# A change to a kernel

A Trainium2 kernel in raw Bass. Each change is traced through the code before it is run; then its result is given, and at the end why.

## The inputs

From the reference program:

~~~python
kernel_name = 'mk_adaln_d2_jaxref_r8_2a34aa'
~~~

The reference program's inputs, by name, type and shape:

~~~text
L0_attn_x: float32 [4, 512, 128]
L0_attn_W_qkv: float32 [128, 384]
L0_attn_W_out: float32 [128, 128]
L0_ffn_w_router: float32 [128, 8]
L0_ffn_w1: float32 [8, 128, 512]
L0_ffn_b1: float32 [8, 512]
L0_ffn_w2: float32 [8, 512, 128]
L0_ffn_b2: float32 [8, 128]
L0_c: float32 [4, 128]
L0_wmod: float32 [128, 768]
L1_attn_Wqkv: float32 [128, 384]
L1_attn_Wproj: float32 [128, 128]
L1_attn_lambda_q1: float32 [64]
L1_attn_lambda_k1: float32 [64]
L1_attn_lambda_q2: float32 [64]
L1_attn_lambda_k2: float32 [64]
L1_ffn_gate_w: float32 [8, 128]
L1_ffn_w1: float32 [8, 448, 128]
L1_ffn_w2: float32 [8, 128, 448]
L1_ffn_w3: float32 [8, 448, 128]
L1_c: float32 [4, 128]
L1_wmod: float32 [128, 768]
~~~

## The kernel

This version passes the check below. Parts that the changes do not touch are left out, as marked.

~~~python
import math
from contextlib import ExitStack
import numpy as np
import concourse.bass as bass
from concourse import mybir
F32 = mybir.dt.float32
BF16 = mybir.dt.bfloat16
I32 = mybir.dt.int32
ALU = mybir.AluOpType
ACT = mybir.ActivationFunctionType
AX = mybir.AxisListType
P = 128
B, T, D = 4, 512, 128
NI = T // P
NT = B * NI
H0, HD = 16, 8
E = 8
F0, F1 = 512, 448
EPS = 1e-5
SHIFT_A, SCALE_A, GATE_A, SHIFT_B, SCALE_B, GATE_B = range(6)
class Chain:
    def __init__(self, eng, sem, base=0):
        self.eng, self.sem, self.base, self.n = eng, sem, base, 0
    def step(self, ins):
        self.n += 1
        ins.then_inc(self.sem, 1)
    def wait(self):
        self.eng.wait_ge(self.sem, self.base + self.n)
    def link(self, ins):
        self.step(ins)
        self.wait()
# ... lines 32 to 40 stand in the diff
    ang = np.arange(T, dtype=np.float32)[:, None] * inv[None, :]
    ang = np.concatenate([ang, ang], axis=1)
    sign = np.array([-1.0] * (HD // 2) + [1.0] * (HD // 2), np.float32)
    cos, sin = np.cos(ang).astype(np.float32), (np.sin(ang) * sign).astype(np.float32)
    tok = np.stack([cos.reshape(P, NI, HD), sin.reshape(P, NI, HD)], axis=1)
    scale = np.float32(HD ** -0.5)
    feat = [np.tile((t * scale).reshape(P, NI, HD).transpose(2, 1, 0).reshape(HD, T), (H0, 1)) for t in (cos, sin)]
    return tok.astype(np.float32), np.stack(feat, axis=1).astype(np.float32)
def phase_setup_and_attention0(nc, dram, sb, ps, sem):
    x_sb, mod = sb["x"], sb["mod"]
    PS = ps
    with ExitStack() as ctx:
        def buf(name, shape, dt=F32):
            return ctx.enter_context(nc.sbuf_tensor(name, shape, dt))
        def semaphore(name):
            return taken(nc, sb, name)
# ... lines 57 to 90 left out
        x_in = [semaphore(f"x_in{b}") for b in range(B)]
        mod_in, mod1_in, attn_in, const_in = (semaphore(n) for n in ("mod_in", "mod1_in", "attn_in", "const_in"))
        squares_in, small_in = semaphore("squares_in"), semaphore("small_in")
        dve, pool = semaphore("dve_a"), semaphore("pool_a")
        silu_done, silu_spread, mod_mm, mod_raw, mod_ready = (semaphore(n) for n in (
            "silu_done", "silu_spread", "mod_mm", "mod_raw", "mod_ready"))
        var_ready, rstd_ready, h_ready, ht_mm, ht_ready = (semaphore(n) for n in (
            "var_ready", "rstd_ready", "h_ready", "ht_mm", "ht_ready"))
        q_mm, q_prod, q_rot, q_min, q_exp, qf_ready = (semaphore(n) for n in (
            "q_mm", "q_prod", "q_rot", "q_min", "q_exp", "qf_ready"))
        k_mm, k_prod, k_rot, k_min, k_exp, kf_ready, v_ready = (semaphore(n) for n in (
            "k_mm", "k_prod", "k_rot", "k_min", "k_exp", "kf_ready", "v_ready"))
        kv_mm, bd_ready, nd_mm, o_ready, ot_mm, ot_ready, out_mm, x_ready, ones_ready = (semaphore(n) for n in (
            "kv_mm", "bd_ready", "nd_mm", "o_ready", "ot_mm", "ot_ready", "out_mm", "x_ready", "ones_ready"))
        block = ctx.enter_context(nc.Block())
        @block.sync
        def _(sp):
            sp.dma_start(c_t[:], dram["c_t"]).then_inc(mod_in, 16)
            sp.dma_start(wmod[:, 0, :], dram["wmod"][:, 0, :]).then_inc(mod_in, 16)
            for b in range(B):
                sp.dma_start(x_sb[:, b * NI:(b + 1) * NI, :],
                             dram["x"][b].rearrange("(p i) d -> p i d", i=NI)).then_inc(x_in[b], 16)
            sp.dma_start(wmod[:, 1, :], dram["wmod"][:, 1, :]).then_inc(mod1_in, 16)
            sp.dma_start(sb["ident"][:], dram["ident"]).then_inc(const_in, 16)
            sp.dma_start(wq[:], dram["wq"]).then_inc(attn_in, 16)
            sp.dma_start(wkv[:], dram["wkv"]).then_inc(attn_in, 16)
            sp.dma_start(rope_f[:], dram["rope_f"]).then_inc(attn_in, 16)
            sp.dma_start(rope_t[:], dram["rope_t"]).then_inc(attn_in, 16)
            sp.dma_start(bdmask[:], dram["bdmask"]).then_inc(attn_in, 16)
            sp.dma_start(wo[:], dram["wo0"]).then_inc(attn_in, 16)
            sp.dma_start(squares_f[:], dram["squares"]).then_inc(squares_in, 16)
            for name in ("falling", "table", "router", "homes", "spare"):
                sp.dma_start(sb[name][:], dram[name]).then_inc(small_in, 16)
            sp.wait_ge(small_in, 5 * 16)
        @block.gpsimd
        def _(gp):
            nc.gpsimd.memset(v_one[:, :, :, D:], 1.0).then_inc(ones_ready, 1)
            nc.gpsimd.memset(sb["minus_half"][:], -0.5).then_inc(pool, 1)
            gp.wait_ge(pool, 1)
            for b in range(B):
                gp.wait_ge(var_ready, b + 1)
                nc.gpsimd.tensor_tensor(rstd[:, b * NI:(b + 1) * NI], veps[:, b * NI:(b + 1) * NI],
                                        sb["minus_half"][:, 0:NI], ALU.pow).then_inc(rstd_ready, 1)
            for b in range(B):
                gp.wait_ge(q_prod, 2 * b + 2)
                nc.gpsimd.tensor_tensor(qr[:, b, :], qc[:, b, :], qs[:, b, :], ALU.add).then_inc(q_rot, 1)
                gp.wait_ge(k_prod, 2 * b + 2)
                nc.gpsimd.tensor_tensor(kr[:, b], kc[:, b], ks[:, b], ALU.add).then_inc(k_rot, 1)
        @block.vector
        def _(ve):
# ... lines 141 to 162 left out
            for b in range(B):
# ... lines 164 to 170 left out
                nc.vector.tensor_scalar(veps[:, b * NI:(b + 1) * NI], mv[:, b * NI:(b + 1) * NI, 1], EPS, None,
                                        ALU.add).then_inc(var_ready, 1)
# ... lines 173 to 185 left out
            for b in range(B):
# ... lines 187 to 190 left out
                for n, dst in enumerate((kc, ks)):
                    nc.vector.tensor_tensor(
                        dst[:, b].rearrange("p i (h d) -> p i h d", d=HD),
                        PS[:, 2:2 + NI, n * D:(n + 1) * D].rearrange("p i (h d) -> p i h d", d=HD),
                        rope_t[:, n].unsqueeze(2).to_broadcast([P, NI, H0, HD]), ALU.mult).then_inc(k_prod, 1)
            ve.wait_ge(squares_in, 16)
            ch.link(nc.vector.tensor_copy(sb["squares"][:], squares_f[:]))
# ... lines 198 to 202 left out
            for b in range(B):
                ve.wait_ge(k_exp, b + 1)
                nc.vector.scalar_tensor_tensor(k_feat[:, b], kr[:, b], 0.0, ke[:, b], ALU.max, ALU.add).then_inc(kf_ready, 1)
                ve.wait_ge(q_exp, b + 1)
                nc.vector.scalar_tensor_tensor(q_feat[:, b], qr[:, b], 0.0, qe[:, b], ALU.max, ALU.add).then_inc(qf_ready, 1)
# ... lines 208 to 210 left out
            for b in range(B):
# ... lines 212 to 215 left out
                nc.vector.tensor_tensor(o[:, b].rearrange("p i (h d) -> p i h d", d=HD),
                                        nd[:, :, 0:D].rearrange("p i (h d) -> p i h d", d=HD),
                                        rden[:, b].unsqueeze(3).to_broadcast([P, NI, H0, HD]), ALU.mult).then_inc(o_ready, 1)
            for b in range(B):
# ... lines 220 to 223 left out
                nc.vector.tensor_tensor(xb, xb, upd[:, b], ALU.add).then_inc(x_ready, 1)
            ve.wait_ge(x_ready, B)
        @block.scalar
        def _(ac):
            ac.wait_ge(mod_in, 2 * 16)
            nc.scalar.activation(silu_c[:, 0, :], c_t[:, 0, :], ACT.Silu).then_inc(silu_done, 1)
            nc.scalar.activation(silu_c[:, 1, :], c_t[:, 1, :], ACT.Silu).then_inc(silu_done, 1)
            def evacuate_mod(layer, banks):
                for b in range(B):
                    b0 = banks + 2 * (b % 2)
                    flat = mod[:, layer, b].rearrange("p a d -> p (a d)")
                    ac.wait_ge(mod_mm, B * layer + b + 1)
                    nc.scalar.copy(flat[:, 0:4 * D], PS[:, b0, :]).then_inc(mod_raw, 1)
                    nc.scalar.copy(flat[:, 4 * D:], PS[:, b0 + 1, 0:2 * D]).then_inc(mod_raw, 1)
            evacuate_mod(0, 0)
            evacuate_mod(1, 0)
            for b in range(B):
                ac.wait_ge(ht_mm, b + 1)
                nc.scalar.copy(h_t[:, b, :], PS[:, 6 + b % 2, :]).then_inc(ht_ready, 1)
            ac.wait_ge(ones_ready, 1)
            for b in range(B):
                ac.wait_ge(k_mm, b + 1)
                ac.wait_ge(k_prod, 2 * b + 2)
                nc.scalar.copy(v_one[:, b, :, 0:D], PS[:, 2:2 + NI, 2 * D:3 * D]).then_inc(v_ready, 1)
            for b in range(B):
                ac.wait_ge(k_min, b + 1)
                nc.scalar.activation(ke[:, b], km[:, b], ACT.Exp).then_inc(k_exp, 1)
                ac.wait_ge(q_min, b + 1)
                nc.scalar.activation(qe[:, b], qm[:, b], ACT.Exp).then_inc(q_exp, 1)
            for b in range(B):
                ac.wait_ge(ot_mm, b + 1)
                nc.scalar.copy(o_t[:, b, :], PS[:, 4 + b % 2, :]).then_inc(ot_ready, 1)
        @block.tensor
        def _(pe):
            def mod_products(layer, banks):
                for b in range(B):
                    if b >= 2:
                        pe.wait_ge(mod_raw, 2 * (B * layer + b - 1))
                    b0 = banks + 2 * (b % 2)
# ... lines 263 to 335 left out
def phase_experts(nc, dram, sb, ps, layer):
# ... lines 337 to 339 left out
    S = most_tiles(K)
    x_sb, mod, PS, ident = sb["x"], sb["mod"], ps, sb["ident"]
    h_rows, back_rows = dram["h_rows"], dram["back_rows"]
    L = f"{layer}"
    with ExitStack() as ctx:
        def buf(name, shape, dt=F32):
            return ctx.enter_context(nc.sbuf_tensor(name + L, shape, dt))
        def semaphore(name):
            return taken(nc, sb, name + L)
# ... lines 349 to 368 left out
        base = buf("f_base", [P, E])
# ... lines 370 to 394 left out
        dve, pool = semaphore("f_dve"), semaphore("f_pool")
        (var_ready, rstd_ready, h_ready, ht_mm, ht_ready, logits_mm, shifted_ready, weight_ready, member_ready,
         ranks_mm, one_hot_ready, slots_mm, rows_ready, eid_ready, h_out, gate_ready, first_choice,
         scaled, upd_ready) = (
             semaphore("f_" + n) for n in (
# ... lines 400 to 402 left out
        hg_in = [semaphore(f"f_hg_in{q}_") for q in range(AHEAD)]
        y_out = [semaphore(f"f_y_out{q}_") for q in range(YR)]
        (hgt_mm, hgt_ready, low_mm, up_mm, low_ready, hid_ready, down_mm, y_ready, sil_ready, x_ready, out_done
         ) = (semaphore("f_" + n) for n in (
             "hgt_mm", "hgt_ready", "low_mm", "up_mm", "low_ready", "hid_ready", "down_mm", "y_ready", "sil_ready",
             "x_ready", "out_done"))
        w_a, w_b = semaphore("f_w_a"), semaphore("f_w_b")
        back_in = [semaphore(f"f_back_in{b}_") for b in range(B)]
        block = ctx.enter_context(nc.Block())
        def w_first(e):
            w = sb["w_up"][layer][0][:, bass.ds(e, 1), :].rearrange("p a f -> p (a f)")
            return w if layer else w[:, 0:F // 2]
        def w_second(e):
            w = sb["w_up"][layer][-1][:, bass.ds(e, 1), :].rearrange("p a f -> p (a f)")
# ... lines 417 to 422 stand in the diff
                             ).then_inc(h_out, 16)
            sp.wait_ge(h_out, 16 * B)
            for q in range(YR):
                sp.wait_ge(y_out[q], 16 * ((S - 1 - q) // YR + 1))
            for b in range(B):
                sp.dma_start(back[:, b * NI:(b + 1) * NI, :, :],
                             back_rows[b * T * K:(b + 1) * T * K, :].rearrange("(p i k) d -> p i k d", p=P, k=K)
                             ).then_inc(back_in[b], 16)
            if layer:
                for b in range(B):
                    sp.wait_ge(x_ready, b + 1)
                    sp.dma_start(dram["out"][b].rearrange("(p i) d -> p i d", i=NI),
                                 x_sb[:, b * NI:(b + 1) * NI, :]).then_inc(out_done, 16)
                sp.wait_ge(out_done, 16 * B)
        @block.gpsimd
        def _(gp):
            for b in range(B):
                gp.wait_ge(var_ready, b + 1)
                nc.gpsimd.tensor_tensor(rstd[:, b * NI:(b + 1) * NI], veps[:, b * NI:(b + 1) * NI],
                                        sb["minus_half"][:, 0:NI], ALU.pow).then_inc(rstd_ready, 1)
            for b in range(B):
                gp.wait_ge(scaled, b + 1)
                hb = h[:, b * NI:(b + 1) * NI, :]
                nc.gpsimd.tensor_tensor(hb, hb, mod[:, layer, b, SHIFT_B:SHIFT_B + 1, :].to_broadcast([P, NI, D]), ALU.add
                                        ).then_inc(h_ready, 1)
            def gather(s):
                if s >= AHEAD:
                    gp.wait_ge(hgt_mm, s - AHEAD + 1)
                nc.gpsimd.indirect_dma_start(
                    out=hg[s % AHEAD][:], out_offset=None, in_=h_rows[:, :],
                    in_offset=bass.IndirectOffsetOnAxis(ap=source[:, s:s + 1], axis=0)).then_inc(hg_in[s % AHEAD], 16)
            def scatter(s):
                gp.wait_ge(y_ready, s + 1)
                nc.gpsimd.indirect_dma_start(
                    out=back_rows[:, :], out_offset=bass.IndirectOffsetOnAxis(ap=home[:, s:s + 1], axis=0),
                    in_=y[s % YR][:], in_offset=None).then_inc(y_out[s % YR], 16)
            gp.wait_ge(h_out, 16 * B)
            gp.wait_ge(rows_ready, 2)
            for s in range(AHEAD):
                gather(s)
            for s in range(S):
                if s + AHEAD < S:
                    gather(s + AHEAD)
                if s >= 2:
                    scatter(s - 2)
            scatter(S - 2)
            scatter(S - 1)
            for b in range(B):
                gp.wait_ge(upd_ready, b + 1)
                xb = x_sb[:, b * NI:(b + 1) * NI, :]
                nc.gpsimd.tensor_tensor(xb, xb, upd[:, b * NI:(b + 1) * NI, :], ALU.add).then_inc(x_ready, 1)
        @block.vector
        def _(ve):
# ... lines 476 to 478 left out
            for b in range(B):
# ... lines 480 to 485 left out
                nc.vector.tensor_scalar(veps[:, b * NI:(b + 1) * NI], mv[:, b * NI:(b + 1) * NI, 1], EPS, None,
                                        ALU.add).then_inc(var_ready, 1)
# ... lines 488 to 515 left out
            else:
                nc.vector.tensor_tensor(member[:], chosen[:, 0], chosen[:, 1], ALU.add).then_inc(member_ready, 1)
# ... lines 518 to 594 left out
            def result(s, e):
# ... lines 596 to 600 left out
                else:
                    bias = sb["b2"][:, bass.ds(e, 1), :].rearrange("p a d -> p (a d)")
                    nc.vector.tensor_tensor(y[s % YR][:], PS[:, 2 + s % 2, 0:D], bias, ALU.add).then_inc(y_ready, 1)
            ve.wait_ge(sb["experts_in"][layer], 16 * sb["experts_loads"][layer])
# ... lines 605 to 635 left out
        def _(ac):
# ... lines 637 to 640 left out
            nc.scalar.activation(weight[:], shifted[:], ACT.Exp).then_inc(weight_ready, 1)
# ... lines 642 to 666 left out
            ac.wait_ge(sb["experts_in"][layer], 16 * sb["experts_loads"][layer])
# ... lines 668 to 687 left out
        def _(pe):
# ... lines 689 to 710 left out
                last = nc.tensor.matmul(rank[:, t + 1:NT + 1, :], sb["ones"],
                                        member[:, t:t + 1, :].to_broadcast([P, NT - t, E]),
                                        start=False, stop=(t == NT - 1), skip_group_check=True)
# ... lines 714 to 719 left out
            w_up, w_down = sb["w_up"][layer], sb["w_down"][layer]
# ... lines 721 to 750 left out
            pe.wait_ge(sb["experts_in"][layer], 16 * sb["experts_loads"][layer])
# ... lines 752 to 763 left out
QH, KVH = 32, 8
JH = QH // KVH
GROUPS = B * KVH
NQ = T // P
CQ, CK = 2 * D // HD, D // 2 // HD
TG = T // KVH
TH = TG // JH
PARTS = 3
ROWS = PARTS * PARTS * HD
LAMBDA_INIT = 0.8 - 0.6 * math.exp(-0.3)
UNITS = GROUPS // 2
PER_B = KVH // 2
# ... lines 776 to 783 stand in the diff
    with ExitStack() as ctx:
        def buf(name, shape, dt=F32):
            return ctx.enter_context(nc.sbuf_tensor("a_" + name, shape, dt))
        def semaphore(name):
            return taken(nc, sb, "a_" + name)
# ... lines 789 to 791 left out
        mask = buf("mask", [P, CK, TG])
        lams = buf("lams", [1, 4, KVH * HD])
        lprod = buf("lprod", [1, 2, KVH * HD])
# ... lines 795 to 804 left out
        h_t = [buf(f"h_t{q}_", [P, T]) for q in range(2)]
        part = [buf(f"part{q}_", [P, PARTS, 3, T], BF16) for q in range(2)]
        rest = [buf(f"rest{q}_", [P, 3, T]) for q in range(2)]
        v_sb = [buf(f"v_sb{q}_", [P, NI, D // 2]) for q in range(2)]
        q_u = [buf(f"q_u{r}_", [ROWS + PARTS, 2, CQ, JH, TH], BF16) for r in range(RING)]
        k_u = [buf(f"k_u{r}_", [ROWS, CK, 2 * TG], BF16) for r in range(RING)]
        k_x = [buf(f"k_x{r}_", [96, T], BF16) for r in range(RING)]
        v_g = [buf(f"v_g{r}_", [P, NQ, 32]) for r in range(2)]
# ... lines 813 to 819 stand in the diff
        r_b = buf("r_b", [P, KVH, TH])
        r_w = buf("r_w", [P, 2, T])
        at = [buf(f"at{b}_", [P, T]) for b in range(B)]
        dve, pool = semaphore("dve"), semaphore("pool")
        w_in, lam_in, var_ready, rstd_ready, scaled, h_ready = (semaphore(n) for n in (
            "w_in", "lam_in", "var_ready", "rstd_ready", "scaled", "h_ready"))
        ht_mm, ht_ready, q_mm, k_mm, v_mm = (semaphore(n) for n in ("ht_mm", "ht_ready", "q_mm", "k_mm", "v_mm"))
        hi_ready, rest_ready, mid_ready, lo_ready, v_ready = (semaphore(n) for n in (
            "hi_ready", "rest_ready", "mid_ready", "lo_ready", "v_ready"))
        parts_out = [semaphore(f"parts_out{b}_") for b in range(B)]
        stage_in = [semaphore(f"stage_in{r}_") for r in range(RING)]
        lam_sum, lam_exp, lam_mm, coef_ready, fills = (semaphore(n) for n in (
# ... lines 832 to 839 stand in the diff
        o_out = [semaphore(f"o_out{r}_") for r in range(2)]
        r_ready, r_out, r_in, n_mul, at_ready = (semaphore(n) for n in ("r_ready", "r_out", "r_in", "n_mul", "at_ready"))
        y_mm, y_ready, z_mm, upd_ready, x_ready = (semaphore(n) for n in ("y_mm", "y_ready", "z_mm", "upd_ready", "x_ready"))
        areas = ((P, slice(0, 2)), (D // 2, slice(2, 3)))
        PARTS_DMAS, STAGE_DMAS, GATHERS = 10, 4, 6
# ... lines 845 to 850 left out
        block = ctx.enter_context(nc.Block())
        @block.sync
        def _(sp):
# ... lines 854 to 856 left out
            sp.dma_start(mask[:], dram["amask"]).then_inc(lam_in, 16)
            def write_part(b, n):
                ready = (hi_ready, mid_ready, lo_ready)[n]
                sp.wait_ge(ready, 2 * b + 1)
                for half in range(2):
                    sp.dma_start(dram["q_parts"][b, n, :, :, :, half * 16:(half + 1) * 16, :].rearrange("d u g c t -> c d (u g) t"),
                                 part[b % 2][:, n, half, :].rearrange("f (u t) -> f u t", t=TG)).then_inc(parts_out[b], 16)
# ... lines 864 to 869 left out
            def stage(u):
                b, n, r = u // PER_B, u % PER_B, u % RING
                sp.wait_ge(parts_out[b], 16 * PARTS_DMAS)
                if u >= RING:
                    g = 2 * (u - RING) + 1
                    sp.wait_ge(score_mm, NE * (g + 1))
                    sp.wait_ge(cut_done, g + 1)
                sp.dma_start(q_u[r][0:ROWS].rearrange("r g c j t -> r (g c j t)"),
                             dram["q_parts"][b, :, :, n].rearrange("a d g c t -> (a d) (g c t)").unsqueeze(1)
                             .to_broadcast([PARTS * HD, PARTS, CQ * 2 * TG])).then_inc(stage_in[r], 16)
                for a in range(PARTS):
                    rows = slice(a * PARTS * HD, (a + 1) * PARTS * HD)
# ... lines 882 to 884 left out
            def values(g):
                if g % KVH == 0:
                    sp.wait_ge(parts_out[g // KVH], 16 * PARTS_DMAS)
                if g >= 2:
                    sp.wait_ge(pv_mm, NQ * (g - 1))
                sp.dma_start(v_g[g % 2][:, :, 0:HD], v_src[g]).then_inc(v_in[g % 2], 16)
# ... lines 891 to 899 left out
            def outputs(g):
                sp.wait_ge(o_copied, g + 1)
                sp.dma_start(dram["o_rows"][g], o_sb[g % 2][:]).then_inc(o_out[g % 2], 16)
            def gather(b):
                for r in range(2):
                    sp.wait_ge(o_out[r], 16 * (KVH // 2) * (b + 1))
                if b >= 2:
                    sp.wait_ge(at_ready, b - 1)
                rows = dram["o_rows"][b * KVH:(b + 1) * KVH].rearrange("n (h a r) f -> n h a r f", h=2, a=2)
                for j in range(JH):
                    sp.dma_start(l_b[b % 2][32 * j:32 * (j + 1)], rows[:, j // 2, j % 2, HD, :].rearrange("n (c t) -> c n t", t=TH)
                                 ).then_inc(o_in, 16)
                for n in range(2):
                    sp.dma_start(o_b[b % 2][:, n, :], rows[:, :, n, 0:HD, :].rearrange("n h d f -> (n h) d f")).then_inc(o_in, 16)
# ... lines 914 to 916 left out
            def factors_in(b):
# ... lines 918 to 920 left out
                for n in range(2):
                    sp.dma_start(r_w[:, n, :], dram["r_rows"][b].rearrange("g (h a) c t -> a (g h) (c t)", a=2)[n]
                                 .unsqueeze(1).to_broadcast([2 * KVH, HD, T])).then_inc(r_in, 16)
# ... lines 924 to 952 left out
        def _(gp):
            def deviations(b):
                gp.wait_ge(var_ready, b + 1)
                nc.gpsimd.tensor_tensor(rstd[:, b * NI:(b + 1) * NI], veps[:, b * NI:(b + 1) * NI],
                                        sb["minus_half"][:, 0:NI], ALU.pow).then_inc(rstd_ready, 1)
            def shift(b):
                gp.wait_ge(scaled, b + 1)
                nc.gpsimd.tensor_tensor(h[b][:], h[b][:], mod[:, 1, b, SHIFT_A:SHIFT_A + 1, :].to_broadcast([P, NI, D]),
                                        ALU.add).then_inc(h_ready, 1)
            def lowest(b):
                q = b % 2
                for n, (rows, at_) in enumerate(areas):
                    gp.wait_ge(mid_ready, 2 * b + n + 1)
                    nc.gpsimd.tensor_tensor(part[q][0:rows, 2, at_], rest[q][0:rows, at_], part[q][0:rows, 1, at_],
                                            ALU.subtract).then_inc(lo_ready, 1)
            def cut_out(g):
                r = g // 2 % RING
                if g % 2 == 0:
                    gp.wait_ge(stage_in[r], 16 * STAGE_DMAS * (g // 2 // RING + 1))
                if g >= RING:
                    gp.wait_ge(score_mm, NE * (g - RING + 1))
                nc.gpsimd.tensor_scalar(k_x[g % RING][0:ROWS, :].rearrange("r (t c) -> r t c", c=CK),
                                        k_u[r][:, :, g % 2 * TG:(g % 2 + 1) * TG].rearrange("r c t -> r t c"),
                                        1.0, 1.0, ALU.mult, ALU.mult).then_inc(cut_done, 1)
            def split_maxima(g):
                q = g % 2
                gp.wait_ge(max_done, NA * (g + 1))
                if g >= 2:
                    gp.wait_ge(max_out[q], 16 * (g // 2))
                nc.gpsimd.tensor_copy(max_p[q][:, 0, :], neg_max[q][:]).then_inc(max_step, 1)
                gp.wait_ge(max_step, 3 * g + 1)
                nc.gpsimd.tensor_tensor(max_rest[:], neg_max[q][:], max_p[q][:, 0, :], ALU.subtract).then_inc(max_step, 1)
                gp.wait_ge(max_step, 3 * g + 2)
# ... lines 986 to 999 stand in the diff
            for r in range(2):
                nc.gpsimd.memset(v_g[r][:], 0.0).then_inc(pool, 1)
                gp.wait_ge(pool, r + 1)
                nc.gpsimd.memset(v_g[r][:, :, HD:HD + 1], 1.0).then_inc(fills, 1)
            gp.wait_ge(fills, RING + 2)
# ... lines 1005 to 1009 left out
            deviations(3)
            shift(2)
            shift(3)
            for b in range(B - 1):
                lowest(b)
# ... lines 1015 to 1026 stand in the diff
                        weighted(b, n)
                    if n == 1:
                        difference(b)
            for n in range(2):
                weighted(B - 1, n)
            difference(B - 1)
            gp.wait_ge(at_ready, B)
        @block.vector
        def _(ve):
            ch = Chain(ve, dve)
            def variances(b):
# ... lines 1038 to 1043 left out
                nc.vector.tensor_scalar(veps[:, b * NI:(b + 1) * NI], mv[:, b * NI:(b + 1) * NI, 1], EPS, None,
                                        ALU.add).then_inc(var_ready, 1)
# ... lines 1046 to 1055 left out
            def remainders(b):
# ... lines 1057 to 1059 left out
                for n, (rows, at_) in enumerate(areas):
                    ve.wait_ge(hi_ready, 2 * b + n + 1)
                    nc.vector.tensor_tensor(rest[q][0:rows, at_], PS[0:rows, 3 + at_.start:3 + at_.stop, :],
                                            part[q][0:rows, 0, at_], ALU.subtract).then_inc(rest_ready, 1)
            def coefficients():
# ... lines 1065 to 1067 left out
                for j in range(JH):
                    rows = slice(32 * j, 32 * (j + 1))
                    if j % 2:
                        nc.vector.tensor_scalar(coef_p[rows], coef[rows, 0:1], LAMBDA_INIT, -(1.0 - LAMBDA_INIT),
                                                ALU.add, ALU.mult).then_inc(coef_ready, 1)
                    else:
                        nc.vector.memset(coef_p[rows], 1.0 - LAMBDA_INIT).then_inc(coef_ready, 1)
            def maximum(g, a):
                ve.wait_ge(max_mm, NA * g + a + 1)
# ... lines 1077 to 1079 left out
                for n, t in enumerate(MAX_GRANULES[a]):
                    width = 32 * (t + 1)
                    found = PS[:, a % 3, off:off + width].rearrange("p (c t) -> p c t", c=CK)
# ... lines 1083 to 1088 left out
            def factors(b):
                ve.wait_ge(o_in, 16 * GATHERS * (b + 1))
# ... lines 1091 to 1107 left out
            nc.vector.tensor_reduce(lsum[:], lprod[:], AX.X, ALU.add).then_inc(lam_sum, 1)
# ... lines 1109 to 1121 left out
            ve.wait_ge(coef_ready, JH)
            factors(B - 1)
            def residual(b):
                ve.wait_ge(z_mm, b + 1)
                nc.vector.tensor_tensor(upd(b), PS[:, 2 + b % 2, :].rearrange("p (i d) -> p i d", i=NI),
                                        mod[:, 1, b, GATE_A:GATE_A + 1, :].to_broadcast([P, NI, D]), ALU.mult).then_inc(upd_ready, 1)
                ve.wait_ge(upd_ready, b + 1)
                xb = x_sb[:, b * NI:(b + 1) * NI, :]
                nc.vector.tensor_tensor(xb, xb, upd(b), ALU.add).then_inc(x_ready, 1)
# ... lines 1131 to 1134 left out
        def _(ac):
# ... lines 1136 to 1142 left out
            def highest(b):
# ... lines 1144 to 1146 left out
                for mm, (rows, at_) in zip((q_mm, k_mm), areas):
                    ac.wait_ge(mm, b + 1)
                    nc.scalar.copy(part[q][0:rows, 0, at_], PS[0:rows, 3 + at_.start:3 + at_.stop, :]
                                   ).then_inc(hi_ready, 1)
                ac.wait_ge(v_mm, b + 1)
                nc.scalar.copy(v_sb[q][:], PS[:, 6, 0:NI * D // 2].rearrange("p (i d) -> p i d", i=NI)).then_inc(v_ready, 1)
            def middle(b):
                q = b % 2
                for n, (rows, at_) in enumerate(areas):
# ... lines 1156 to 1172 stand in the diff
                    ac.wait_ge(o_out[g % 2], 16 * (g // 2))
                nc.scalar.copy(o_sb[g % 2][:], PS[:, 7, :]).then_inc(o_copied, 1)
            rows_t(0)
            highest(0)
            rows_t(1)
# ... lines 1178 to 1185 left out
            nc.scalar.activation(lexp[:], lsum[:], ACT.Exp).then_inc(lam_exp, 1)
# ... lines 1187 to 1200 left out
        def _(pe):
# ... lines 1202 to 1225 left out
            def max_scores(g, a):
                r = g // 2 % RING
                if a == 0 and g % 2 == 0:
                    pe.wait_ge(stage_in[r], 16 * STAGE_DMAS * (g // 2 // RING + 1))
                if NA * g + a >= 3:
                    pe.wait_ge(max_done, NA * g + a - 2)
                queries = q_u[r][0:ROWS].rearrange("r g c j t -> r g (c j) t")
                off = 0
                for t in MAX_GRANULES[a]:
                    width = 32 * (t + 1)
                    last = nc.tensor.matmul(PS[:, a % 3, off:off + width], queries[:, g % 2, :, t],
                                            k_u[r][:, :, g % 2 * TG:g % 2 * TG + 4 * (t + 1)], start=True, stop=True)
# ... lines 1238 to 1271 stand in the diff
            pe.wait_ge(w_in, 2 * 16)
            for b in range(B - 1):
                transposed(b + 1)
                products(b)
            for a in range(NA):
# ... lines 1277 to 1281 left out
            for a in range(NA):
                max_scores(1, a)
            pe.wait_ge(coef_ready, JH)
            pe.wait_ge(v_ready, B)
            pe.wait_ge(rest_ready, 2 * B)
            pe.wait_ge(fills, RING + 2)
            for g in range(GROUPS):
                def rows(*which):
                    if g + 2 < GROUPS:
# ... lines 1291 to 1314 stand in the diff
                pe.wait_ge(at_ready, b + 1)
                if b >= 2:
                    pe.wait_ge(y_ready, b - 1)
                for i in range(NQ):
                    last = nc.tensor.matmul(PS[:, b % 2, i * D:(i + 1) * D], at[b][:, i * P:(i + 1) * P], wproj[:],
                                            start=True, stop=True)
                last.then_inc(y_mm, 1)
                pe.wait_ge(y_ready, b + 1)
                if b >= 2:
                    pe.wait_ge(upd_ready, b - 1)
# ... lines 1325 to 1349 stand in the diff
            "x": ctx.enter_context(nc.sbuf_tensor("x_sb", [P, NT, D], F32)),
            "mod": ctx.enter_context(nc.sbuf_tensor("mod", [P, 2, B, 6, D], F32)),
            "ident": ctx.enter_context(nc.sbuf_tensor("ident", [P, P], F32)),
            "minus_half": ctx.enter_context(nc.sbuf_tensor("minus_half", [P, NT], F32)),
# ... lines 1354 to 1360 stand in the diff
        sb["squares"] = squares
        for n, name in enumerate(("below", "ones", "ident_b", "mask")):
            sb[name] = squares[:, n, :]
        sb["router"] = keep("router", [P, 2, E])
        sb["homes"] = keep("homes", [P, 2, 3, NT])
        sb["spare"] = keep("spare", [P, most_tiles(2)])
        sb["experts_in"] = [ctx.enter_context(nc.semaphore(f"experts_in{n}")) for n in range(2)]
# ... lines 1368 to 1374 stand in the diff
                def now(name, shape):
                    return inner.enter_context(nc.sbuf_tensor(name, shape, F32))
# ... lines 1377 to 1393 stand in the diff
    perm = np.arange(D).reshape(H0, 2, HD // 2)[:, ::-1, :].reshape(D)
    wqkv0 = a["L0_attn_W_qkv"]
    wq, wk, wv = wqkv0[:, 0:D], wqkv0[:, D:2 * D], wqkv0[:, 2 * D:]
    rope_t, rope_f = rope_constants()
    head = np.arange(D) // HD
    bdmask = np.concatenate([head[:, None] == head[None, :], head[:, None] == np.arange(H0)[None, :]], axis=1)
    out = {
        "x": a["L0_attn_x"],
        "c_t": np.stack([a["L0_c"].T, a["L1_c"].T], axis=1),
        "wmod": np.stack([a["L0_wmod"], a["L1_wmod"]], axis=1),
        "wq": np.stack([wq, wq[:, perm]], axis=1),
        "wkv": np.stack([wk, wk[:, perm], wv], axis=1),
        "wo0": a["L0_attn_W_out"],
        "rope_t": rope_t, "rope_f": rope_f,
        "bdmask": bdmask.astype(np.float32),
        "ident": np.eye(P, dtype=np.float32),
    }
    out["falling"] = np.tile(np.arange(E, 0, -1, dtype=np.float32), (P, 1))
    out["table"] = np.tile(np.concatenate([np.arange(16) * P, np.arange(P)]).astype(np.float32), (P, 1))
    above = np.triu(np.ones((P, P)), 1)
    token = np.arange(B * T).reshape(B, P, NI).transpose(1, 0, 2).reshape(P, NT)
# ... lines 1415 to 1426 stand in the diff
    out["b1_0"], out["b2_0"] = a["L0_ffn_b1"].reshape(E, 4, F0 // 4).transpose(2, 0, 1), a["L0_ffn_b2"]
    out["wqkv1"], out["wproj"] = a["L1_attn_Wqkv"], a["L1_attn_Wproj"]
    out["lams"] = np.stack([a[f"L1_attn_lambda_{n}"] for n in ("q1", "q2", "k1", "k2")])[None]
    out["w1_1"] = a["L1_ffn_w1"].transpose(2, 0, 1)
    out["w3_1"] = a["L1_ffn_w3"].transpose(2, 0, 1)
    out["w2_1"] = a["L1_ffn_w2"].transpose(2, 0, 1).reshape(4, F1 // 4, E, D).transpose(1, 2, 0, 3)
    return {k: np.ascontiguousarray(v) for k, v in out.items()}
SCRATCH = {
    "h_rows": (B * T, D), "back_rows": (2 * B * T + most_tiles(2) * P, D),
    "q_parts": (B, PARTS, HD, PER_B, 2, CQ, TG), "k_parts": (B, PARTS, HD, PER_B, CK, 2 * TG), "v_rows": (B, T, D // 2),
    "r_rows": (B, KVH, JH, CQ, TH), "m_rows": (2, PARTS, P, TH), "o_rows": (GROUPS, P, T),
}
SPLIT = ("q_parts", "k_parts", "m_rows")
def kernel(**inputs):
# ... lines 1441 to 1444 left out
    dram = {k: nc.dram_tensor(f"in_{k}", v.shape, mybir.dt.from_np(v.dtype), kind="ExternalInput").ap()
            for k, v in arrays.items()}
    for k, shape in SCRATCH.items():
        dram[k] = nc.dram_tensor(f"scratch_{k}", shape, BF16 if k in SPLIT else F32).ap()
    dram["out"] = nc.dram_tensor("out", (B, T, D), F32, kind="ExternalOutput").ap()
# ... lines 1450 to 1452 left out
~~~

## The check

Each version is built for the chip and then run in the instruction-level simulator with its race detector on. The run must end, and the outputs must be finite and agree with the reference within bounds. A version can fail by a data race, a semaphore race, a deadlock, NaN or inf, wrong values, a read of memory that it has not written, or a refusal by the build. The simulator fills memory that was never written with NaN and refuses most reads of bytes that still belong to an earlier tile.

## Change 1, to the kernel above

~~~diff
--- before.py
+++ after.py
@@ -32,9 +32,8 @@
 def taken(nc, sb, name):
     sb["taken"].append(nc.alloc_semaphore(name))
     return sb["taken"][-1]
-def end_phase(nc, sb):
-    nc.clear_and_free_semaphores(sb["taken"])
-    nc.all_engine_barrier()
+def end_phase(sb):
+    sb["earlier"] += sb["taken"]
     sb["taken"] = []
 def rope_constants():
     inv = (1.0 / np.float32(500000.0) ** (np.arange(0, HD, 2, dtype=np.float32) / np.float32(HD))).astype(np.float32)
@@ -417,6 +416,18 @@
             return w if layer else w[:, F // 2:]
         @block.sync
         def _(sp):
+            loaded = sb["experts_in"][layer]
+            if layer == 0:
+                sp.dma_start(sb["w_up"][0][0][:], dram["w1_0"]).then_inc(loaded, 16)
+                sp.dma_start(sb["w_down"][0][:], dram["w2_0"]).then_inc(loaded, 16)
+                sp.dma_start(sb["b1"][:], dram["b1_0"]).then_inc(loaded, 16)
+                sp.dma_start(sb["b2"][:], dram["b2_0"].unsqueeze(0).to_broadcast([P, E, D])).then_inc(loaded, 16)
+            else:
+                for dst, name in zip(sb["w_up"][1], ("w1_1", "w3_1")):
+                    sp.dma_start(dst[:], dram[name]).then_inc(loaded, 16)
+                for half in range(2):
+                    sp.dma_start(sb["w_down"][1][0:F1 // 4, half * (E // 2):(half + 1) * (E // 2)],
+                                 dram["w2_1"][:, half * (E // 2):(half + 1) * (E // 2)]).then_inc(loaded, 16)
             for b in range(B):
                 sp.wait_ge(h_ready, b + 1)
                 sp.dma_start(h_rows[b * T:(b + 1) * T, :].rearrange("(p i) d -> p i d", i=NI), h[:, b * NI:(b + 1) * NI, :]
@@ -776,8 +787,9 @@
 RING = 3
 MASKED = -3.0e38
 MAX_GRANULES = [(15,), (14,), (13,), (12,), (11, 3), (10, 4), (9, 5), (8, 6), (7, 2, 1, 0)]
-EXP_TILES = [(0, [0, 1]), (0, [2, 3]), (1, [0, 1]), (1, [2, 3]), (2, [0, 1, 2, 3]), (3, [0, 1, 2, 3])]
-NA, NE = len(MAX_GRANULES), len(EXP_TILES)
+SLOTS = [(kb, tq) for kb in range(NQ) for tq in range(kb, NQ)]
+FIRST = [SLOTS.index((kb, kb)) for kb in range(NQ)]
+NA, NE = len(MAX_GRANULES), len(SLOTS) // 2
 NORM_AT = 3
 def phase_attention1(nc, dram, sb, ps):
     x_sb, mod, PS, ident = sb["x"], sb["mod"], ps, sb["ident"]
@@ -813,7 +825,7 @@
         neg_max = [buf(f"neg_max{r}_", [P, TH]) for r in range(2)]
         max_rest = buf("max_rest", [P, TH])
         max_p = [buf(f"max_p{r}_", [P, PARTS, TH], BF16) for r in range(2)]
-        prob = [[buf(f"prob{r}_{kb}_", [P, JH, CQ, TH - 4 * kb]) for kb in range(NQ)] for r in range(2)]
+        prob = [buf(f"prob{r}_", [P, len(SLOTS), JH, 4, CQ]) for r in range(2)]
         o_sb = [buf(f"o_sb{r}_", [P, T]) for r in range(2)]
         o_b = [buf(f"o_b{r}_", [P, 2, T]) for r in range(2)]
         l_b = [buf(f"l_b{r}_", [P, KVH, TH]) for r in range(2)]
@@ -832,8 +844,8 @@
             "lam_sum", "lam_exp", "lam_mm", "coef_ready", "fills"))
         max_mm, max_done, max_step, mparts_ready, cut_done = (semaphore(n) for n in (
             "max_mm", "max_done", "max_step", "mparts_ready", "cut_done"))
-        score_mm, exp_done, pv_mm, o_copied, o_in = (semaphore(n) for n in (
-            "score_mm", "exp_done", "pv_mm", "o_copied", "o_in"))
+        score_mm, exp_done, masked, pv_mm, o_copied, o_in = (semaphore(n) for n in (
+            "score_mm", "exp_done", "masked", "pv_mm", "o_copied", "o_in"))
         v_in = [semaphore(f"v_in{r}_") for r in range(2)]
         max_out = [semaphore(f"max_out{r}_") for r in range(2)]
         max_in = [semaphore(f"max_in{r}_") for r in range(2)]
@@ -986,14 +998,17 @@
                 nc.gpsimd.tensor_copy(max_p[q][:, 1, :], max_rest[:]).then_inc(max_step, 1)
                 gp.wait_ge(max_step, 3 * g + 3)
                 nc.gpsimd.tensor_tensor(max_p[q][:, 2, :], max_rest[:], max_p[q][:, 1, :], ALU.subtract).then_inc(mparts_ready, 1)
+            def causal(g, kb):
+                gp.wait_ge(exp_done, NE * g + FIRST[kb] // 2 + 1)
+                block_p = prob[g % 2][:, FIRST[kb]].rearrange("p j t c -> p j (t c)")
+                nc.gpsimd.affine_select(out=block_p, in_=block_p, pattern=[[0, JH], [1, P]], compare_op=ALU.is_ge, fill=0.0,
+                                        base=0, channel_multiplier=-1).then_inc(masked, 1)
             def weighted(b, n):
                 gp.wait_ge(r_in, 32 * (b + 1))
                 nc.gpsimd.tensor_tensor(o_b[b % 2][:, n, :], o_b[b % 2][:, n, :], r_w[:, n, :], ALU.mult).then_inc(n_mul, 1)
             def difference(b):
                 gp.wait_ge(n_mul, 2 * (b + 1))
-                nc.gpsimd.tensor_tensor(at[b][:].rearrange("p (t c) -> p c t", c=CQ),
-                                        o_b[b % 2][:, 0, :].rearrange("p (c t) -> p c t", t=TH),
-                                        o_b[b % 2][:, 1, :].rearrange("p (c t) -> p c t", t=TH), ALU.add).then_inc(at_ready, 1)
+                nc.gpsimd.tensor_tensor(at[b][:], o_b[b % 2][:, 0, :], o_b[b % 2][:, 1, :], ALU.add).then_inc(at_ready, 1)
             for r in range(RING):
                 nc.gpsimd.memset(k_x[r][64:96, :], 1.0).then_inc(fills, 1)
             gp.wait_ge(fills, RING)
@@ -1015,12 +1030,16 @@
             cut_out(0)
             cut_out(1)
             split_maxima(0)
+            nc.clear_and_free_semaphores(sb["earlier"])
             lowest(B - 1)
             for g in range(GROUPS):
+                if g + 1 < GROUPS:
+                    split_maxima(g + 1)
+                causal(g, 0)
                 if g + 2 < GROUPS:
                     cut_out(g + 2)
-                if g + 1 < GROUPS:
-                    split_maxima(g + 1)
+                for kb in range(1, NQ):
+                    causal(g, kb)
                 if g >= KVH:
                     b, n = g // KVH - 1, g % KVH - NORM_AT - 3
                     if 0 <= n < 2:
@@ -1156,17 +1175,13 @@
                     ac.wait_ge(rest_ready, 2 * b + n + 1)
                     nc.scalar.copy(part[q][0:rows, 1, at_], rest[q][0:rows, at_]).then_inc(mid_ready, 1)
             def exponentials(g, e):
-                kb, heads = EXP_TILES[e]
-                width = T - kb * P
-                per = 512 // width
-                banks = len(heads) // per
                 ac.wait_ge(score_mm, NE * g + e + 1)
                 if e == 0 and g >= 2:
                     ac.wait_ge(pv_mm, NQ * (g - 1))
-                b0 = 3 + 2 * (e % 2)
-                nc.scalar.activation(
-                    prob[g % 2][kb][:, heads[0]:heads[-1] + 1].rearrange("p j c t -> p (j c t)").rearrange("p (n w) -> p n w", n=banks),
-                    PS[:, b0:b0 + banks, 0:per * width], ACT.Exp, scale=HD ** -0.5).then_inc(exp_done, 1)
+                b0 = 3 + 2 * ((NE * g + e) % 2)
+                nc.scalar.activation(prob[g % 2][:, 2 * e:2 * e + 2].rearrange("p s j t c -> p (s j) t c"),
+                                     PS[:, b0:b0 + 2, :].rearrange("p s (j c t) -> p (s j) t c", j=JH, t=4),
+                                     ACT.Exp, scale=HD ** -0.5).then_inc(exp_done, 1)
             def copy_outputs(g):
                 ac.wait_ge(pv_mm, NQ * (g + 1))
                 if g >= 2:
@@ -1238,34 +1253,26 @@
                     off += width
                 last.then_inc(max_mm, 1)
             def scores(g, e):
-                kb, heads = EXP_TILES[e]
-                width = T - kb * P
-                per = 512 // width
                 if e == 0:
                     pe.wait_ge(max_in[g % 2], 16 * loads(g))
                     pe.wait_ge(cut_done, g + 1)
                 if NE * g + e >= 2:
                     pe.wait_ge(exp_done, NE * g + e - 1)
-                queries = q_u[g // 2 % RING][:].rearrange("r g c j t -> r g j c t")[:, g % 2, :, :, 4 * kb:]
-                for n in range(len(heads) // per):
-                    j = heads[0] + n * per
-                    nc.tensor.matmul(PS[:, 3 + 2 * (e % 2) + n, 0:per * width], k_x[g % RING][0:ROWS + PARTS, kb * P:(kb + 1) * P],
-                                     queries[:, j:j + per], start=True, stop=False)
-                for n in range(len(heads) // per):
-                    found = PS[:, 3 + 2 * (e % 2) + n, 0:per * width].rearrange("p (j c t) -> p j c t", j=per, c=CQ)
-                    last = nc.tensor.matmul(found[:, :, :, 0:4], sb["ident_b"],
-                                            sb["mask"].rearrange("p (c t) -> p c t", c=CQ).unsqueeze(1).to_broadcast([P, per, CQ, 4]),
-                                            start=False, stop=True)
+                queries = q_u[g // 2 % RING][:].rearrange("r g c j t -> r g j c t")
+                for n, (kb, tq) in enumerate(SLOTS[2 * e:2 * e + 2]):
+                    last = nc.tensor.matmul(PS[:, 3 + 2 * ((NE * g + e) % 2) + n, :], k_x[g % RING][0:ROWS + PARTS, kb * P:(kb + 1) * P],
+                                            queries[:, g % 2, :, :, 4 * tq:4 * tq + 4], start=True, stop=True)
                 last.then_inc(score_mm, 1)
             def values(g, kb):
-                pe.wait_ge(exp_done, NE * g + (2, 4, 5, 6)[kb])
+                pe.wait_ge(masked, NQ * g + kb + 1)
+                pe.wait_ge(exp_done, NE * g + (FIRST[kb] + NQ - kb - 1) // 2 + 1)
                 if kb == 0:
                     pe.wait_ge(v_in[g % 2], 16 * loads(g))
                     if g >= 1:
                         pe.wait_ge(o_copied, g)
                 for j in range(JH):
-                    last = nc.tensor.matmul(PS[32 * j:32 * (j + 1), 7, :].rearrange("p (c t) -> p c t", t=TH)[:, :, 4 * kb:],
-                                            v_g[g % 2][:, kb, :], prob[g % 2][kb][:, j],
+                    last = nc.tensor.matmul(PS[32 * j:32 * (j + 1), 7, kb * P:].rearrange("p (q f) -> p q f", f=P), v_g[g % 2][:, kb, :],
+                                            prob[g % 2][:, FIRST[kb]:FIRST[kb] + NQ - kb, j].rearrange("p q a b -> p q (a b)"),
                                             start=(kb == 0), stop=(kb == NQ - 1), tile_position=(0, 32 * j))
                 last.then_inc(pv_mm, 1)
             transposed(0)
@@ -1291,24 +1298,23 @@
                         for a in which:
                             max_scores(g + 2, a)
                 scores(g, 0)
+                rows(0)
                 scores(g, 1)
+                rows(1)
                 if g >= 1:
-                    values(g - 1, 2)
-                    values(g - 1, 3)
-                rows(0, 1)
+                    for kb in range(1, NQ):
+                        values(g - 1, kb)
+                rows(2)
                 scores(g, 2)
-                rows(2)
+                rows(3, 4)
                 scores(g, 3)
-                rows(3)
+                rows(5)
                 values(g, 0)
-                rows(4)
+                rows(6)
                 scores(g, 4)
-                rows(5)
-                values(g, 1)
-                scores(g, 5)
-                rows(6, 7, 8)
-            values(GROUPS - 1, 2)
-            values(GROUPS - 1, 3)
+                rows(7, 8)
+            for kb in range(1, NQ):
+                values(GROUPS - 1, kb)
             pe.wait_ge(max_done, NA * GROUPS)
             pe.wait_ge(exp_done, NE * GROUPS)
             for b in range(B):
@@ -1325,25 +1331,6 @@
                 for i in range(NQ):
                     last = nc.tensor.matmul(PS[:, 2 + b % 2, i * D:(i + 1) * D], y_t(b)[:, i, :], wproj[:], start=True, stop=True)
                 last.then_inc(z_mm, 1)
-def load_experts0(nc, dram, sb):
-    with nc.Block() as block:
-        @block.sync
-        def _(sp):
-            done = sb["experts_in"][0]
-            sp.dma_start(sb["w_up"][0][0][:], dram["w1_0"]).then_inc(done, 16)
-            sp.dma_start(sb["w_down"][0][:], dram["w2_0"]).then_inc(done, 16)
-            sp.dma_start(sb["b1"][:], dram["b1_0"]).then_inc(done, 16)
-            sp.dma_start(sb["b2"][:], dram["b2_0"].unsqueeze(0).to_broadcast([P, E, D])).then_inc(done, 16)
-def load_experts1(nc, dram, sb):
-    with nc.Block() as block:
-        @block.sync
-        def _(sp):
-            done = sb["experts_in"][1]
-            for dst, name in zip(sb["w_up"][1], ("w1_1", "w3_1")):
-                sp.dma_start(dst[:], dram[name]).then_inc(done, 16)
-            for half in range(2):
-                sp.dma_start(sb["w_down"][1][0:F1 // 4, half * (E // 2):(half + 1) * (E // 2)],
-                             dram["w2_1"][:, half * (E // 2):(half + 1) * (E // 2)]).then_inc(done, 16)
 def build(nc, dram, upto=9):
     with ExitStack() as ctx:
         sb = {
@@ -1354,7 +1341,7 @@
         }
         def keep(name, shape, dt=F32):
             return ctx.enter_context(nc.sbuf_tensor(name, shape, dt))
-        sb["taken"] = []
+        sb["taken"], sb["earlier"] = [], []
         sb["falling"] = keep("falling", [P, E])
         sb["table"] = keep("table", [P, TABLE])
         squares = keep("squares", [P, 4, P], BF16)
@@ -1368,7 +1355,7 @@
         sb["experts_loads"] = [4, 4]
         ps = ctx.enter_context(nc.psum_tensor("banks", [P, 8, 512], F32))
         phase_setup_and_attention0(nc, dram, sb, ps, None)
-        end_phase(nc, sb)
+        end_phase(sb)
         sb["w_up"], sb["w_down"] = [None, None], [None, None]
         if upto >= 2:
             with ExitStack() as inner:
@@ -1377,17 +1364,15 @@
                 sb["w_up"][0] = [now("w1_0", [P, E, F0])]
                 sb["w_down"][0] = now("w2_0", [P, E, 4, D])
                 sb["b1"], sb["b2"] = now("b1_0", [P, E, 4]), now("b2_0", [P, E, D])
-                load_experts0(nc, dram, sb)
                 phase_experts(nc, dram, sb, ps, 0)
-            end_phase(nc, sb)
+            end_phase(sb)
         if upto >= 3:
             phase_attention1(nc, dram, sb, ps)
-            end_phase(nc, sb)
+            end_phase(sb)
         if upto >= 4:
             with ExitStack() as inner:
                 sb["w_up"][1] = [inner.enter_context(nc.sbuf_tensor(n, [P, E, F1], F32)) for n in ("w1_1", "w3_1")]
                 sb["w_down"][1] = inner.enter_context(nc.sbuf_tensor("w2_1", [P, E, 4, D], F32))
-                load_experts1(nc, dram, sb)
                 phase_experts(nc, dram, sb, ps, 1)
 def layouts(inputs):
     a = {k: np.asarray(v) for k, v in inputs.items()}
@@ -1415,12 +1400,11 @@
     row = np.stack([token, 2 * token, 2 * token + 1], axis=1)
     out["homes"] = np.stack([row // PIECE, row % PIECE], axis=1).astype(np.float32)
     out["spare"] = 2 * B * T + np.arange(most_tiles(2) * P, dtype=np.float32).reshape(-1, P).T
-    late = np.arange(P)[:, None, None] > np.arange(4)[None, None, :] * CQ + np.arange(CQ)[None, :, None]
     key = np.arange(4)[None, :] * CK + np.arange(CK)[:, None]
     amask = np.zeros((P, CK, TG))
     amask[:, :, TG - 4:] = (key[None] > (np.arange(P) // JH)[:, None, None]) * MASKED
     out["amask"] = amask.astype(np.float32)
-    out["squares"] = np.stack([above, np.ones((P, P)), np.eye(P), late.reshape(P, P) * MASKED], axis=1).astype(np.float32)
+    out["squares"] = np.stack([above, np.ones((P, P)), np.eye(P), np.zeros((P, P))], axis=1).astype(np.float32)
     out["router"] = np.stack([a["L0_ffn_w_router"], a["L1_ffn_gate_w"].T], axis=1)
     out["w1_0"] = a["L0_ffn_w1"].transpose(1, 0, 2)
     out["w2_0"] = a["L0_ffn_w2"].reshape(E, 4, F0 // 4, D).transpose(2, 0, 1, 3)
~~~

### Trace

1. The diff, in order:
   - `end_phase` drops the clear and `all_engine_barrier`; it moves `taken` into `earlier`.
   - The expert loads move from their own Blocks to the head of the SP stream in `phase_experts`.
   - `EXP_TILES` becomes `SLOTS`/`FIRST`; `NE` changes.
   - `prob` becomes one buffer per parity, and semaphore `masked` is new.
   - GpSimd gains `causal`, `difference` loses its permutation, the clear of `earlier` is added, and the loop order changes.
   - `exponentials`, `scores`, `values` and the PE loop order change (banks 3-7).
   - The load functions are removed, `build` follows, and the `late` mask becomes zeros.

2. Constants. `SLOTS` is kb 0 with tq 0..3, kb 1 with 1..3, kb 2 with 2..3, kb 3 with 3: 10 slots. `FIRST` = [0,4,7,9], `NE` = 5. With D=128, HD=8, T=512: CQ=32, CK=8, TG=64, TH=16, ROWS=72. `prob` per partition is 10*4*4*32 = 5120 floats. The old form was 4*32*(16+12+8+4) = 5120 floats, so space does not grow.

3. Scores. Tile e writes slots 2e and 2e+1 into banks `3 + 2 * ((NE * g + e) % 2) + n`. The moving operand `[:, g % 2, :, :, 4 * tq:4 * tq + 4]` is 4*32*4 = 512 columns in order (j c t), one full bank, with three free dims. The Trainium skill's PSUM page limits one matmul to one bank; this meets it exactly. Each is `start=True, stop=True`.

4. Does odd NE break the two-deep bank rotation? Let N = 5g+e. PE waits `exp_done >= N-1` for N≥2, so tile N-2, which used the same banks, is read. N=5 (g=1, e=0) uses banks 5,6 and needs exp_done 4, covering tile 3, which used 5,6. Tile 4 used 3,4. N=159 is alike. ACT uses the same parity expression. Rotation closes.

5. Exponentials. The source is `p s (j c t) -> p (s j) t c`: s stride 512 and j stride 128 merge to stride 128, count 8; t has stride 1, c stride 4. The destination `p s j t c -> p (s j) t c` is [P,8,4,32]. Shapes agree. Slots are stored (j, t, c), so a query's place in its slot is t*32+c, its natural order within 128.

6. `causal`. `prob[g%2][:, FIRST[kb]]` viewed [P,4,128] has pattern value q - p, kept when ≥0. Partition p is key kb*128+p, since `cut_out` writes k_x as (t c). The removed `late` was p > t*CQ+c masked, the exact complement. Only diagonal slots need masking, and slots 0,4,7,9 are those. The operand is SBUF, legal for GpSimd.

7. Can an unmasked future score overflow? The maxima still cover only permitted keys, so a future score minus the maximum may be positive. It enters exp with scale 0.354, so overflow needs a raw excess near 250. Queries and keys are short 8-element heads of normalised activations. If it stayed finite the select overwrites it with 0; such a large excess looks improbable, a residual risk on data.

8. Waits for the select. `exp_done >= 5g + FIRST[kb]//2 + 1`: kb 0→1, 1→3, 2→4, 3→5. Slot 4 is in tile 2, slot 7 in tile 3, slot 9 in tile 4. `values` waits `masked >= 4g+kb+1` and exp_done offsets 2,4,5,5 for last slots 3,6,8,9. Every byte read is written and selected. Reuse: ACT at g≥2, e=0 waits `pv_mm >= 4(g-1)`, meaning all values through g-2, which themselves waited for the selects. Closed.

9. Values. Output `PS[32j:..., 7, kb*P:]` is [32,4-kb,128], and moving data [P,4-kb,128] matches. kb 0 starts all 512 columns; later kb accumulate onto columns from kb*128. At g≥1, kb 0 waits `o_copied >= g`. Bank 7 is ordered against the ACT copy.

10. Output order changed from (c t) to natural. Is `gather` stale, as `l_b` still uses `"n (c t) -> c n t"`? It maps idx to (idx//16, idx%16), and `r_rows` read as `(c t)` flattens back to idx. The coefficient is constant over each 32-partition j range, so visible use is elementwise; the factor lines themselves are left out. `o_b` is idx-ordered, and `difference` now adds with no permutation, giving `at` in natural order as before. What looked like a stale permutation is consistent.

11. Deadlock. For g=0, PE runs scores 0..3, then values(0,0) needs masked 1. GpSimd first runs `split_maxima(1)`, needing max_done 18, whose matmuls precede the loop. Then `causal(0,0)` needs exp_done 1. For g=8, values(7,1..3) come after scores(8,1) and need masked 32. GpSimd iteration 7 needs exp_done 40 and `cut_out(9)`, which needs score_mm 35 and its staging. All derive from PE iteration 7 or earlier. scores(8,0) needs `split_maxima(8)`, done at the head of iteration 7, and `cut_out(8)`, from iteration 6. values(8,0) needs o_copied 8, whose pv_mm 32 is issued before it; it still precedes scores(8,4), as before. Last: g=31 skips the guarded calls, and values(31,1..3) need masked 128 = 4*32. The `weighted` waits at g=14 need r_in from batch 0, whose values finished in iteration 8. No cycle is visible. The ACT loop body is left out.

12. The clear. The old clear followed the Block exit directly with no wait, so Block exit already ordered all engines before it. The new clear runs on semaphores of two finished phases, inside the third. Their waits lie before that Block. Reuse begins in experts 1, after the attention Block exit. `experts_in` is not in `taken`. The attention semaphores, added to `earlier` later, are neither cleared nor reused.

13. Semaphore count: phase 0 lists 44, experts roughly 45 plus ring sizes, attention 59, about 150 together. The hardware has 256 per the Trainium skill's overview; the builder's own reserve is not printed. After the free, experts 1 reuses released ones.

14. Expert loads. Buffers may alias the earlier phase's, and the SP loads start after that phase's Block exit. Four loads per layer give 64, matching `16 * sb["experts_loads"]`. The consumers printed on DVE, ACT and PE wait for it. Removing the extra barrier leaves Block exit as the ordering.

15. The riskiest new accesses are the in-place select on `prob`, closed by `pe.wait_ge(masked, NQ * g + kb + 1)` and the pv_mm wait, and the mid-phase clear, closed by Block exit. No printed line shows a fault. Residual risks are the semaphore reserve, removed barriers and unmasked exp. The forecast is a pass.

Verdict before the run: it passes the check (chance of passing: 79 in 100).

### Result

The version passed the check. It also gave the right result on a Trainium2 chip.

## Why change 1 passed

A near version failed with a data race:

~~~text
PsumBankConflict: PSUM bank conflict (core 0): Activation READ(banks) and the earlier PE WRITE(banks) both use PSUM bank 3, partitions 0-31, and nothing orders them: the earlier instruction is PE instruction #500 and engine Activation is only synchronized with PE instructions through #493.
Prior Instruction I-7048 :  PE Matmult wait:S[a_exp_done]>=4 out=[dt.float32@banks_set+1536:[[4096, 128], [1, 512]]] in=[dt.bfloat16@a_q_u0__set+2048:[[4096, 75], [16, 4], [64, 32], [1, 4]], dt.bfloat16@a_k_x1__set:[[512, 75], [1, 128]]] start_tensor_calc=True stop_tensor_calc=True tile_size=(128, 128) tile_position=(0, 0) 
[cut]
~~~

From that version to this one:

~~~diff
--- before.py
+++ after.py
@@ -1179,5 +1179,5 @@
                 if e == 0 and g >= 2:
                     ac.wait_ge(pv_mm, NQ * (g - 1))
-                b0 = 3 + 2 * (e % 2)
+                b0 = 3 + 2 * ((NE * g + e) % 2)
                 nc.scalar.activation(prob[g % 2][:, 2 * e:2 * e + 2].rearrange("p s j t c -> p (s j) t c"),
                                      PS[:, b0:b0 + 2, :].rearrange("p s (j c t) -> p (s j) t c", j=JH, t=4),
@@ -1261,5 +1261,5 @@
                 queries = q_u[g // 2 % RING][:].rearrange("r g c j t -> r g j c t")
                 for n, (kb, tq) in enumerate(SLOTS[2 * e:2 * e + 2]):
-                    last = nc.tensor.matmul(PS[:, 3 + 2 * (e % 2) + n, :], k_x[g % RING][0:ROWS + PARTS, kb * P:(kb + 1) * P],
+                    last = nc.tensor.matmul(PS[:, 3 + 2 * ((NE * g + e) % 2) + n, :], k_x[g % RING][0:ROWS + PARTS, kb * P:(kb + 1) * P],
                                             queries[:, g % 2, :, :, 4 * tq:4 * tq + 4], start=True, stop=True)
                 last.then_inc(score_mm, 1)
~~~

The riskiest point is the score rotation through PSUM banks 3-6. `NE` is `len(SLOTS) // 2`, now 5, so a bank choice by `e % 2` would restart at each group. Tile (g=0, e=4) and the next tile (g=1, e=0) would then both use banks 3 and 4.

PE's wait is `exp_done >= NE * g + e - 1`. At global tile 5 that is 4, which proves only tiles 0 to 3 were read. Tile 4's exponential may still be reading bank 3 while PE writes it.

The near version's message matches. The Matmult waits `a_exp_done >= 4`, writes at offset 1536 = 3 * 512 (bank 3), and reads `a_k_x1_`, hence g=1 and e=0. The Activation reader is likely tile 4's exponential, since the message does not name it.

Here both engines use `3 + 2 * ((NE * g + e) % 2)`. Tile 5 takes banks 5 and 6, last used by tile 3, which `exp_done >= 4` covers. In general, tile N reuses the banks of N-2, and the wait proves N-2 was read.

The rule comes from the message, and from the Trainium skill's PSUM page: two engines on one bank and quadrant at once raise an error, so accesses must be guarded by bank. The old six tiles were even, so `e % 2` equalled the global parity there. This version also gave the right result on a chip; no chip run of the near version is shown.

The trace in hindsight. The forecast was right. Step 4 decided it: it takes N=5, shows that the wait value 4 covers tile 3 in banks 5 and 6, and places tile 4 in banks 3 and 4. That is exactly the pair on which the near version fails.

Step 13 is false in "experts roughly 45 plus ring sizes". The printed names give 2 + 19 + 11 + 2 + 4 = 38, plus `AHEAD` and `YR`. The total stays below the 256 on the core, of which some are reserved, unless the rings are large.

Step 7 rested on a guess about the data. Step 12 rested on what Block exit orders, and step 10 partly on factor lines left out. The pass settles, for the tested inputs, that the unmasked exponentials do no harm, that this build accepts the semaphore count, and that the race detector accepts the removed barriers.

To carry over. When a change alters how many tiles each group has, and tiles alternate PSUM banks by a per-group index, check the first tile of the next group: its banks must be those of the tile that its wait proves was read.
